# A change to a kernel

A Trainium2 kernel in raw Bass. Each change is traced through the code before it is run; then its result is given, and at the end why.

## The inputs

The reference program's inputs, by name, type and shape:

~~~text
x: float32 [8, 256, 512]
ctx_2048: float32 [8, 256, 512]
mask_Bx1x2048_fk1: float32 [8, 1, 512]
L0_attn_Wq: float32 [512, 512]
L0_attn_Wk: float32 [512, 512]
L0_attn_Wv: float32 [512, 512]
L0_attn_Wu: float32 [512, 512]
L0_attn_Wo: float32 [512, 512]
L0_xattn_Wq: float32 [256, 256]
L0_xattn_bq: float32 [256]
L0_xattn_Wk: float32 [256, 256]
L0_xattn_bk: float32 [256]
L0_xattn_Wv: float32 [256, 256]
L0_xattn_bv: float32 [256]
L0_ffn_router_weight: float32 [16, 512]
L0_ffn_router_bias: float32 [16]
L0_ffn_gate_up_proj: float32 [16, 512, 1024]
L0_ffn_gate_up_proj_bias: float32 [16, 1024]
L0_ffn_down_proj: float32 [16, 512, 512]
L0_ffn_down_proj_bias: float32 [16, 512]
~~~

## The kernel

This version passes the check below. Parts that the changes do not touch are left out, as marked.

~~~python
from contextlib import ExitStack
import concourse.bass as bass
from concourse import mybir
F32 = mybir.dt.float32
F32R = mybir.dt.float32r
BF16 = mybir.dt.bfloat16
I32 = mybir.dt.int32
U32 = mybir.dt.uint32
ALU = mybir.AluOpType
ACT = mybir.ActivationFunctionType
AX = mybir.AxisListType
P = 128
B, L, D = 8, 256, 512
TOK = B * L
NT = TOK // P
KC = D // P
LN_EPS = 1e-5
SPLITS = ((0, 0), (0, 1), (1, 0))
# ... lines 19 to 22 left out
def wait_apart(engine, registers, constant, *waits):
    values = []
    for (_, value), register in zip(waits, registers):
        if not isinstance(value, int):
            engine.reg_mov(register, value)
            value = register
        values.append(value)
    engine.wait_ge(*constant)
    for (semaphore, _), value in zip(waits, values):
        engine.wait_ge(semaphore, value)
def linear_attention(nc, A, x1):
    H, DH = 16, 32
    INV_SCALE = DH ** -0.5
    NG, TPG = 4, 4
    GT = TPG * P
    WQ, WK, WV, WU, WO = range(5)
    with ExitStack() as ctx:
        def sb(name, shape, dt=F32):
            return ctx.enter_context(nc.sbuf_tensor(name, shape, dt))
        def sem(name):
            return ctx.enter_context(nc.semaphore(name))
# ... lines 44 to 54 left out
        ident = sb("ident1", [P, P])
# ... lines 56 to 66 left out
        def bank(name):
            return ctx.enter_context(nc.psum_tensor(name, [P, D], F32))
        ps_q0, ps_k, ps_v, ps_u = bank("ps_q0"), bank("ps_k"), bank("ps_v"), bank("ps_u")
        ps_kv, ps_o, ps_t, ps_w = bank("ps_kv"), bank("ps_o"), bank("ps_t"), bank("ps_w")
        q_banks = [ps_k, ps_v, ps_u, ps_q0]
        w_loaded = [sem("w_loaded_even"), sem("w_loaded_odd")]
# ... lines 73 to 76 left out
        xT_hi = sem("xT_hi")
        xT_lo = sem("xT_lo")
# ... lines 79 to 81 left out
        k_kept, v_kept, u_kept = sem("k_kept"), sem("v_kept"), sem("u_kept")
# ... lines 83 to 86 left out
        y_made, y_added, y_stats, y_moments, y_rstd, x1_made = (
            sem("y_made"), sem("y_added"), sem("y_stats"), sem("y_moments"), sem("y_rstd"), sem("x1_made"))
# ... lines 89 to 107 left out
        def _(pool):
# ... lines 109 to 125 left out
            def gate(t, slot):
# ... lines 127 to 253 left out
        def _(dve):
            held = spare_registers(dve, "held1", 1)
# ... lines 256 to 331 left out
        def _(pe):
            def q_block(g, m, first):
# ... lines 334 to 340 left out
                for wi, xi in SPLITS:
                    for c in range(KC):
                        mm = nc.tensor.matmul(q_banks[m][:], w_split[:, WQ, wi, c, m * P:(m + 1) * P],
# ... lines 344 to 346 left out
            def project(g, i, w, first):
# ... lines 348 to 358 left out
                for wi, xi in SPLITS:
                    for c in range(KC):
                        mm = nc.tensor.matmul(out[:], xT_split[:, xi, c, i * P:(i + 1) * P],
# ... lines 362 to 364 left out
            def kv(b, slot):
# ... lines 366 to 369 left out
                for c in range(KC):
                    for i in range(2):
                        mm = nc.tensor.matmul(ps_kv[:, c * P:(c + 1) * P], k_sb[:, slot + i, c * P:(c + 1) * P],
                                              v_sb[:, slot + i, c * P:(c + 1) * P], start=(i == 0), stop=(i == 1))
                mm.then_inc(kv_made, 1)
            def attend(g, i, o_bank, first):
# ... lines 376 to 386 left out
                for c in range(KC):
                    mm = nc.tensor.matmul(o_bank[:, c * P:(c + 1) * P], qT[:, c, i * P:(i + 1) * P],
                                          kv_sb[:, c, :], start=True, stop=True)
                mm.then_inc(o_made, 1)
            def transpose_o(t):
# ... lines 392 to 394 left out
                for c in range(KC):
                    mm = nc.tensor.transpose(ps_t[:, c * P:(c + 1) * P], o_sb[:, c * P:(c + 1) * P], ident[:])
                mm.then_inc(t_made, 1)
            def project_out(t):
# ... lines 399 to 404 left out
                for wi, oi in SPLITS:
                    for c in range(KC):
                        mm = nc.tensor.matmul(ps_w[:], oT_split[:, oi, c, :], w_split[:, WO, wi, c, :],
# ... lines 408 to 453 left out
def cross_attention(nc, A, S, x):
    H, DH, C, T = 16, 16, 2 * P, D
    NQ, HQ, NC = 4, 4, T // P
    PENALTY = 4e6
    ROWS_A, ROWS_B = 6 * DH + 9, 6 * DH + 12
# ... lines 459 to 461 left out
    with ExitStack() as ctx:
        def sb(name, shape, dt=F32):
            return ctx.enter_context(nc.sbuf_tensor(name, shape, dt))
        def sem(name):
            return ctx.enter_context(nc.semaphore(name))
# ... lines 467 to 471 left out
        ident = sb("ident2", [P, P])
# ... lines 473 to 500 left out
        ps_a = [ctx.enter_context(nc.psum_tensor(f"ps_a{i}", [P, 2, T], F32)) for i in range(2)]
        ps_b = [ctx.enter_context(nc.psum_tensor(f"ps_b{i}", [P, T], F32)) for i in range(2)]
        ps_pv = ctx.enter_context(nc.psum_tensor("ps_pv", [P, T], F32))
        ps_misc = ctx.enter_context(nc.psum_tensor("ps_misc", [P, T], F32))
# ... lines 505 to 531 left out
        def _(sp):
            held = spare_registers(sp, "held2", 1)
            def wait(semaphore, value):
# ... lines 535 to 550 left out
            def load_stack(b, q, first):
# ... lines 552 to 554 left out
                for qk, stack in ((0, q_stack), (1, k_stack)):
# ... lines 556 to 558 left out
                    for n in (3, 2, 1):
                        dst = stack[at_row:at_row + n * DH, heads, :].rearrange("r h t -> r (h t)")
# ... lines 561 to 604 left out
            for r, i in enumerate((0, 1, 2, 3, 3, 3, 4, 4, 5)):
                if r == 0:
                    wait(rows_made, 6)
                sp.dma_start(S["rows_q"][:, r, :], row_parts[:, i, :]).then_inc(rows_stored, 16)
            for r, i in enumerate((6, 6, 6, 0, 1, 2, 0, 1, 0, 6, 6, 6)):
                sp.dma_start(S["rows_k"][:, r, :], row_parts[:, i, :]).then_inc(rows_stored, 16)
            wait(rows_stored, 16 * 21)
            for i in range(4):
                store_parts(0, i)
            wait(v_staged, 2)
# ... lines 615 to 646 left out
            def inputs_after(b):
                wait(v_staged, 2 * b + 4)
# ... lines 649 to 662 left out
            wait(x2_stored, 16 * B)
        @block.gpsimd
        def _(pool):
# ... lines 666 to 668 left out
            def split(b, i):
                k, s = 4 * b + i, i % 2
                pool.wait_ge(part1, k + 1)
                nc.gpsimd.tensor_tensor(rest[:, s], full[:, s], parts[:, s, 0], ALU.subtract).then_inc(rest1, 1)
                pool.wait_ge(part2, k + 1)
                nc.gpsimd.tensor_tensor(parts[:, s, 2], rest[:, s], parts[:, s, 1], ALU.subtract).then_inc(part3, 1)
            def finish_heads(b):
                pool.wait_ge(out_loaded, 80 * b + 80)
                nc.gpsimd.tensor_tensor(inv_sb[:], inv_sb[:], mask_out[:].unsqueeze(1).to_broadcast([P, 2, T]),
                                        ALU.mult).then_inc(attn_scaled, 1)
                pool.wait_ge(attn_scaled, b + 1)
                nc.gpsimd.tensor_tensor(num_sb[:], num_sb[:], inv_sb[:], ALU.mult).then_inc(attn_masked, 1)
# ... lines 681 to 703 left out
        def _(act):
# ... lines 705 to 712 left out
            def keep_o(b, q, first):
# ... lines 714 to 716 left out
                nc.scalar.activation(o_sb[:, q % 2], ps_pv[:], ACT.Copy).then_inc(o_kept, 1)
# ... lines 718 to 730 left out
        def _(dve):
            held = spare_registers(dve, "held2", 1)
            def row_split(src, j, k):
                nc.vector.tensor_copy(row_parts[:, j], src[:]).then_inc(mask_step, 1)
                dve.wait_ge(mask_step, k + 1)
                nc.vector.tensor_tensor(rest_rows[:], src[:], row_parts[:, j], ALU.subtract).then_inc(mask_step, 1)
# ... lines 737 to 739 left out
                nc.vector.tensor_tensor(row_parts[:, j + 2], rest_rows[:], row_parts[:, j + 1],
                                        ALU.subtract).then_inc(rows_made, 1)
            dve.wait_ge(consts_loaded, 96)
            nc.vector.memset(row_parts[:, 6], 1.0).then_inc(rows_made, 1)
            nc.vector.tensor_scalar(pen_rows[:], m_rows[:], -1.0, PENALTY, ALU.add, ALU.mult).then_inc(mask_step, 1)
# ... lines 745 to 756 left out
            def keep_max(m):
                dve.wait_ge(misc_made, m + 1)
                nc.vector.tensor_scalar(neg_max[:], ps_misc[0:HQ * NC, 0:P], -1.0, None, ALU.mult).then_inc(misc_kept, 1)
            def cut_max(k, m, first=False):
# ... lines 761 to 765 left out
                nc.vector.tensor_tensor(neg_rest[:], neg_max[:], neg_parts[:, 0], ALU.subtract).then_inc(max_step, 1)
# ... lines 767 to 769 left out
                nc.vector.tensor_tensor(neg_parts[:, 2], neg_rest[:], neg_parts[:, 1],
                                        ALU.subtract).then_inc(max_ready, 1)
            def keep_qk(b, i, m, first=False):
# ... lines 773 to 778 left out
                nc.vector.scalar_tensor_tensor(full[:, s], ps_misc[:], bias_qk[:, s, i // 2:i // 2 + 1], mask_in[:],
                                               ALU.add, ALU.mult).then_inc(misc_kept, 1)
# ... lines 781 to 787 left out
            def stage_v(b, i, m, first=False):
# ... lines 789 to 795 left out
                nc.vector.tensor_copy(mask_now[:, 2 * i:2 * i + 2],
                                      mask_col[:, bass.ds(b, 1), 2 * i:2 * i + 2].squeeze(1)).then_inc(v_staged, 1)
            def fill_v(b, first=False):
# ... lines 799 to 801 left out
                for c in range(NC):
                    nc.vector.tensor_scalar(v_aug[:, c, :, 0:DH], v_stage[:, c].rearrange("p (h d) -> p h d", h=H),
                                            mask_now[:, c:c + 1], None, ALU.mult).then_inc(v_filled, 1)
# ... lines 805 to 807 left out
            def moments(b):
                dve.wait_ge(attn_masked, b + 1)
                nc.vector.tensor_tensor(num_sb[:], num_sb[:], x[:, bass.ds(2 * b, 2), :], ALU.add).then_inc(y_added, 1)
# ... lines 811 to 813 left out
                wait_apart(dve, held, (consts_set, 2), (y_stats, 4 * b + 2))
# ... lines 815 to 817 left out
                nc.vector.tensor_scalar(mean_var[:, :, 1], mean_var[:, :, 1], LN_EPS, None, ALU.add).then_inc(
# ... lines 819 to 877 left out
        def _(pe):
            def scores_max(k, b, q, c, i, first=False):
# ... lines 880 to 883 left out
                for j in range(2):
                    h = HQ * q + 2 * i + j
                    mm = nc.tensor.matmul(ps_a[i][:, j], q_stack[0:ROWS_A, h, c * P:(c + 1) * P],
                                          k_stack[0:ROWS_A, h, :], start=True, stop=True)
                mm.then_inc(a_made[i], 1)
# ... lines 889 to 897 left out
            def values(b, q, c, first):
# ... lines 899 to 905 left out
                for g in range(HQ):
                    mm = nc.tensor.matmul(ps_pv[32 * g:32 * g + 32, :], v_aug[:, c, HQ * q + g, :],
                                          probs[:, c % 2, g], start=(c == 0), stop=(c == NC - 1))
                mm.then_inc(pv_made, 1)
# ... lines 910 to 912 left out
            def project_qk(b, i, m, first=False):
# ... lines 914 to 917 left out
                for c in range(2):
                    rhs = ctx_sb[:, c] if s else x[:, bass.ds(2 * b + c, 1), :].squeeze(1)
                    mm = nc.tensor.matmul(ps_misc[:], w2[:, s, c, o * P:(o + 1) * P], rhs,
                                          start=(c == 0), stop=(c == 1))
                mm.then_inc(misc_made, 1)
            def project_v(b, i, m):
                free_misc(m, False)
                for j in range(2):
                    sc = 2 * i + j
                    for c in range(2):
                        mm = nc.tensor.matmul(ps_misc[:, j * C:(j + 1) * C], ctx_sb[:, c, sc * P:(sc + 1) * P],
                                              w2[:, 2, c, :], start=(c == 0), stop=(c == 1))
                mm.then_inc(misc_made, 1)
            def transpose_max(m, par, k):
# ... lines 932 to 934 left out
                nc.tensor.transpose(ps_misc[0:HQ * NC, 0:P], row_max[:, par].rearrange("p h c -> p (h c)"),
                                    ident[:]).then_inc(misc_made, 1)
# ... lines 937 to 972 left out
                            if s in (1, 2, 5, 6):
                                i = (1, 2, 5, 6).index(s)
                                project_qk(b + 1, i, m + (1, 2, 4, 5)[i])
                            elif s in (9, 10):
                                project_v(b + 1, s - 9, m + s - 2)
            batch(0, True, False)
            with pe.Fori(1, B - 1) as b:
                batch(b, False, False)
# ... lines 981 to 990 stand in the diff
        def sem(name):
            return ctx.enter_context(nc.semaphore(name))
        rw = sb("rw", [P, KC, E_])
        rb = sb("rb", [P, E_])
        ident = sb("ident3", [P, P])
        before = sb("before", [P, P])
        ones = sb("ones3", [P, P])
        iota_p = sb("iota_p", [P, 1])
        iota_f = sb("iota_f", [P, P])
        xT = sb("xT3", [P, 2, KC, P])
# ... lines 1001 to 1012 stand in the diff
        n_tiles = sb("n_tiles", [P, E_])
# ... lines 1014 to 1025 stand in the diff
        payload = sb("payload", [P, 2, K_TOP, 2, TILES])
        empty = sb("empty", [P, TILES])
# ... lines 1028 to 1035 stand in the diff
        ps_s = ctx.enter_context(nc.psum_tensor("ps_s", [P, D], F32))
        loaded, set_ = sem("loaded3"), sem("set3")
        x_turned, x_kept, logit_made = sem("x_turned"), sem("x_kept"), sem("logit_made")
        step = sem("route_step")
        gap_made, exp_made = sem("gap_made"), sem("exp_made")
        sel_made, rank_made = sem("sel_made"), sem("rank_made")
        onehot_made, spread_done = sem("onehot_made"), sem("spread_done")
        dummy_stored, acc_stored = sem("dummy_stored"), sem("acc_stored")
        block = ctx.enter_context(nc.Block())
        @block.sync
        def _(sp):
            sp.dma_start(rw[:], A["router_w"]).then_inc(loaded, 16)
            sp.dma_start(rb[:], A["router_b"].to_broadcast([P, E_])).then_inc(loaded, 16)
            sp.dma_start(ident[:], A["ident"]).then_inc(loaded, 16)
# ... lines 1050 to 1059 stand in the diff
        def _(pool):
# ... lines 1061 to 1066 stand in the diff
                act.wait_ge(x_turned, t + 1)
                if t >= 2:
# ... lines 1069 to 1074 stand in the diff
        def _(dve):
            done = [0]
            def chain(instruction):
                done[0] += 1
                instruction.then_inc(step, 1)
                dve.wait_ge(step, done[0])
            dve.wait_ge(loaded, 96)
            dve.wait_ge(set_, 3)
            for t in range(NT):
                dve.wait_ge(logit_made, t + 1)
            chain(nc.vector.tensor_tensor(logits[:], ps_l[:, 0:NT * E_].rearrange("p (t e) -> p t e", t=NT),
                                          rb[:].unsqueeze(1).to_broadcast([P, NT, E_]), ALU.add))
            for t in range(NT):
                last = nc.vector.max(top[:, t], logits[:, t])
            chain(last)
            for t in range(NT):
                last = nc.vector.max_index(top_i[:, t], top[:, t], logits[:, t])
            nc.vector.tensor_tensor(gap[:], top[:, :, 0:K_TOP], top[:, :, 0:1].to_broadcast([P, NT, K_TOP]),
# ... lines 1093 to 1100 stand in the diff
            nc.vector.tensor_scalar(token1[:], iota_f[:, 0:NT], float(P), iota_p[:, 0:1], ALU.mult,
                                    ALU.add).then_inc(sel_made, 1)
            dve.wait_ge(exp_made, 1)
            chain(nc.vector.tensor_reduce(total[:], share[:], AX.X, ALU.add))
            chain(nc.vector.reciprocal(total[:], total[:]))
            chain(nc.vector.tensor_tensor(share[:], share[:], total[:].unsqueeze(2).to_broadcast([P, NT, K_TOP]),
                                          ALU.mult))
            dve.wait_ge(rank_made, 1)
            chain(nc.vector.tensor_copy(base[:], ps_r[:, NT * E_:(NT + 1) * E_]))
            chain(nc.vector.scalar_tensor_tensor(over[:], iota_f[:, 0:E_].unsqueeze(1).to_broadcast([P, E_, E_]),
                                                 float(P), base[:].unsqueeze(2).to_broadcast([P, E_, E_]),
# ... lines 1112 to 1131 left out
            for t in range(NT):
# ... lines 1133 to 1135 left out
                nc.vector.tensor_tensor(in_tile[:, s], iota_f[:].unsqueeze(1).to_broadcast([P, K_TOP, P]),
                                        lo_f[:, kk].unsqueeze(2).to_broadcast([P, K_TOP, P]), ALU.is_equal)
                chain(nc.vector.tensor_tensor(of_tile[:, s], iota_f[:, 0:TILES].unsqueeze(1).to_broadcast(
                    [P, K_TOP, TILES]), hi_f[:, kk].unsqueeze(2).to_broadcast([P, K_TOP, TILES]), ALU.is_equal))
                nc.vector.tensor_scalar(payload[:, s, :, 0], of_tile[:, s], token1[:, t:t + 1], None, ALU.mult)
                nc.vector.tensor_tensor(payload[:, s, :, 1], of_tile[:, s], share[:, t].unsqueeze(2).to_broadcast(
                    [P, K_TOP, TILES]), ALU.mult).then_inc(onehot_made, 1)
            chain(nc.vector.tensor_tensor(past[:], tile_end[0:1].unsqueeze(1).to_broadcast([1, TILES, E_]),
                                          iota_f[0:1, 0:TILES].unsqueeze(2).to_broadcast([1, TILES, E_]), ALU.is_le))
            chain(nc.vector.tensor_reduce(expert_f[:], past[:], AX.X, ALU.add))
# ... lines 1146 to 1151 stand in the diff
            chain(nc.vector.tensor_scalar(iota_p[:], iota_p[:], float(DUMMY + 1), None, ALU.add))
            chain(nc.vector.tensor_scalar(empty[:], empty[:], iota_p[:, 0:1], -1.0, ALU.mult, ALU.add))
            chain(nc.vector.tensor_tensor(tok_f[:], ps_s[:, 0:TILES], empty[:], ALU.add))
            chain(nc.vector.tensor_copy(G["token"][:], tok_f[:]))
            chain(nc.vector.tensor_copy(G["weight"][:], ps_s[:, TILES:2 * TILES]))
        @block.tensor
        def _(pe):
            pe.wait_ge(loaded, 96)
            def turn(t):
                if t >= 2:
                    pe.wait_ge(x_kept, t - 1)
                for c in range(KC):
                    mm = nc.tensor.transpose(ps_t[t % 2][:, c * P:(c + 1) * P], x[:, t, c * P:(c + 1) * P], ident[:])
                mm.then_inc(x_turned, 1)
            turn(0)
            for t in range(NT):
# ... lines 1168 to 1170 left out
                for c in range(KC):
                    mm = nc.tensor.matmul(ps_l[:, t * E_:(t + 1) * E_], xT[:, t % 2, c], rw[:, c, :],
                                          start=(c == 0), stop=(c == KC - 1))
                mm.then_inc(logit_made, 1)
            pe.wait_ge(sel_made, 1)
            nc.tensor.matmul(ps_r[:, 0:NT * E_], before[:], sel[:].rearrange("p t e -> p (t e)"),
                             start=True, stop=False, skip_group_check=True)
            nc.tensor.matmul(ps_r[:, 0:NT * E_], ones[:], sofar[:, 0:NT].rearrange("p t e -> p (t e)"),
                             start=False, stop=True, skip_group_check=True)
            nc.tensor.matmul(ps_r[:, NT * E_:(NT + 1) * E_], ones[:], sofar[:, NT], start=False, stop=True,
                             skip_group_check=True).then_inc(rank_made, 1)
            for t in range(NT):
                pe.wait_ge(onehot_made, t + 1)
                for k in range(K_TOP):
                    mm = nc.tensor.matmul(ps_s[:, 0:2 * TILES], in_tile[:, t % 2, k],
# ... lines 1186 to 1392 stand in the diff
            return ctx.enter_context(nc.sbuf_tensor(name, shape, dt))
        def sem(name):
            return ctx.enter_context(nc.semaphore(name))
        G4 = 4
        NG = NT // G4
        acc = sb("acc_sb", [P, NT, D])
        res = sb("res_sb", [P, NT, D])
        stats = sb("stats5", [P, NT, 6])
# ... lines 1401 to 1403 left out
        loaded = [sem(f"acc_loaded{i}") for i in range(NG)]
# ... lines 1405 to 1409 left out
        def _(sp):
            for g in range(NG):
                sp.dma_start(acc[:, G4 * g:G4 * g + G4], S["acc"][G4 * g * P:G4 * (g + 1) * P, :].rearrange(
                    "(t p) d -> p t d", p=P)).then_inc(loaded[g], 16)
# ... lines 1414 to 1428 left out
        def _(dve):
            def moments_of(g):
                dve.wait_ge(loaded[g], 16)
                for t in range(G4 * g, G4 * g + G4):
                    nc.vector.bn_stats(stats[:, t], acc[:, t]).then_inc(stats_made, 1)
# ... lines 1434 to 1438 left out
                nc.vector.tensor_scalar(mean_var[:, ts, 1], mean_var[:, ts, 1], LN_EPS, None, ALU.add).then_inc(
                    var_eps, 1)
            def apply(g):
                dve.wait_ge(rstd_made, g + 1)
                for t in range(G4 * g, G4 * g + G4):
                    nc.vector.tensor_scalar(res[:, t], acc[:, t], mean_var[:, t, 0:1], rstd[:, t:t + 1],
                                            ALU.subtract, ALU.mult).then_inc(normed, 1)
# ... lines 1446 to 1450 left out
SCRATCH = {
# ... lines 1452 to 1457 left out
    "x2": ([TOK + P, D], F32),
    "acc": ([TOK + P, D], F32),
}
def decoder_layer(nc, A, out):
    S = {name: nc.dram_tensor(f"scratch_{name}", shape, dt).ap() for name, (shape, dt) in SCRATCH.items()}
    with ExitStack() as ctx:
        def sb(name, shape, dt):
            return ctx.enter_context(nc.sbuf_tensor(name, shape, dt))
        G = {
# ... lines 1467 to 1472 stand in the diff
        with ExitStack() as keep:
# ... lines 1474 to 1481 stand in the diff
           L0_ffn_router_weight, L0_ffn_router_bias, L0_ffn_gate_up_proj, L0_ffn_gate_up_proj_bias,
           L0_ffn_down_proj, L0_ffn_down_proj_bias):
    import numpy as np
    import concourse.bacc as bacc
    from concourse.bass_utils import run_bass_kernel_spmd
    def rows_in(w):
        w = np.asarray(w)
        return w.reshape(-1, P, w.shape[-1]).transpose(1, 0, 2)
    tokens = np.asarray(x).reshape(TOK, D)
    mask = np.asarray(mask_Bx1x2048_fk1).reshape(B, D)
    gate_up, down = np.asarray(L0_ffn_gate_up_proj), np.asarray(L0_ffn_down_proj)
    gate_up_b = np.asarray(L0_ffn_gate_up_proj_bias)
    arrays = {
# ... lines 1495 to 1512 left out
        "iota_f": np.tile(np.arange(P, dtype=np.float32), (P, 1)),
# ... lines 1514 to 1523 left out
~~~

## The check

Each version is built for the chip and then run in the instruction-level simulator with its race detector on. The run must end, and the outputs must be finite and agree with the reference within bounds. A version can fail by a data race, a semaphore race, a deadlock, NaN or inf, wrong values, a read of memory that it has not written, or a refusal by the build. The simulator fills memory that was never written with NaN and refuses most reads of bytes that still belong to an earlier tile. The race detector takes semaphore waits and drains, with what follows from them, as order. Queue order serves between TensorE's matmuls and transposes, except in the row-tile case below; on another engine it does not order a compute instruction's write after an earlier compute instruction's read, whatever the distance. It also counts as data races, when nothing orders them, two engines on one PSUM bank and 32-partition quadrant, reads included; two matmuls from different row tiles of one tiling mode into one bank and quadrant; and two Pool instructions in which different Q7 cores both read or both write the same 16 partitions, the cores being counted from each operand's start partition. A wait on an engine's compute instruction covers its earlier compute instructions. Most reads of SBUF or PSUM bytes last written under another tensor's name are refused, padding included.

## Change 1, to the kernel above

~~~diff
--- before.py
+++ after.py
@@ -981,10 +981,10 @@
             batch(B - 1, False, True)
             values(B - 1, NQ - 1, NC - 1, False)
 E_, K_TOP = 16, 4
-TILES = TOK * K_TOP // P + E_
+TILES = (TOK * K_TOP + E_ * (P - 1)) // P
 DUMMY = TOK
-def route(nc, A, S, x, G):
-    W = NT * K_TOP
+def route(nc, A, S, x, G, W):
+    NP = NT * K_TOP
     with ExitStack() as ctx:
         def sb(name, shape, dt=F32):
             return ctx.enter_context(nc.sbuf_tensor(name, shape, dt))
@@ -1001,12 +1001,12 @@
         logits = sb("logits", [P, NT, E_])
         top = sb("top", [P, NT, 8])
         top_i = sb("top_i", [P, NT, 8], U32)
-        top_f = sb("top_f", [P, W])
+        top_f = sb("top_f", [P, NP])
         gap = sb("gap", [P, NT, K_TOP])
         share = sb("share", [P, NT, K_TOP])
         total = sb("total", [P, NT])
-        chosen = sb("chosen", [P, W, E_])
-        picked = sb("picked", [P, W, E_])
+        chosen = sb("chosen", [P, NP, E_])
+        picked = sb("picked", [P, NP, E_])
         sel = sb("sel", [P, NT, E_])
         sofar = sb("sofar", [P, NT + 1, E_])
         over = sb("over", [P, E_, E_])
@@ -1014,12 +1014,12 @@
         tile_end = sb("tile_end", [P, E_])
         base = sb("base", [P, E_])
         place = sb("place", [P, NT, E_])
-        slot = sb("slot", [P, W])
-        slot_i = sb("slot_i", [P, W], I32)
-        hi_i = sb("hi_i", [P, W], I32)
-        lo_i = sb("lo_i", [P, W], I32)
-        hi_f = sb("hi_f", [P, W])
-        lo_f = sb("lo_f", [P, W])
+        slot = sb("slot", [P, NP])
+        slot_i = sb("slot_i", [P, NP], I32)
+        hi_i = sb("hi_i", [P, NP], I32)
+        lo_i = sb("lo_i", [P, NP], I32)
+        hi_f = sb("hi_f", [P, NP])
+        lo_f = sb("lo_f", [P, NP])
         token1 = sb("token1", [P, NT])
         in_tile = sb("in_tile", [P, 2, K_TOP, P])
         of_tile = sb("of_tile", [P, 2, K_TOP, TILES])
@@ -1028,8 +1028,8 @@
         tok_f = sb("tok_f", [P, TILES])
         past = sb("past", [1, TILES, E_])
         expert_f = sb("expert_f", [1, TILES])
-        expert_i = sb("expert_i", [1, TILES], I32)
-        zero = sb("zero3", [P, D])
+        new_f = sb("new_f", [1, TILES])
+        zero = sb("zero3", [P, P])
         ps_t = [ctx.enter_context(nc.psum_tensor(f"ps_t{i}", [P, D], F32)) for i in range(2)]
         ps_l = ctx.enter_context(nc.psum_tensor("ps_l", [P, D], F32))
         ps_r = ctx.enter_context(nc.psum_tensor("ps_r", [P, D], F32))
@@ -1050,10 +1050,18 @@
             sp.dma_start(before[:], A["before"]).then_inc(loaded, 16)
             sp.dma_start(iota_p[:], A["iota_p"]).then_inc(loaded, 16)
             sp.dma_start(iota_f[:], A["iota_f"]).then_inc(loaded, 16)
+            load_weights(sp, A, W, 0)
+            load_biases(sp, A, W, 0, 0)
+            load_biases(sp, A, W, 1, 1)
+            sp.dma_start(W["ident"][:], A["ident"]).then_inc(W["small_loaded"][1], 16)
             sp.dma_start(S["acc"][0:TOK, :].rearrange("(t p) d -> p t d", p=P), x[:]).then_inc(acc_stored, 16)
             sp.wait_ge(set_, 3)
-            sp.dma_start(S["x2"][TOK:TOK + P, :], zero[:]).then_inc(dummy_stored, 16)
-            sp.dma_start(S["acc"][TOK:TOK + P, :], zero[:]).then_inc(dummy_stored, 16)
+            zeros = zero[:].unsqueeze(1).to_broadcast([P, KC, P])
+            sp.dma_start(S["x2"][TOK:TOK + P, :].rearrange("p (c d) -> p c d", c=KC), zeros).then_inc(dummy_stored, 16)
+            sp.dma_start(S["acc"][TOK:TOK + P, :].rearrange("p (c d) -> p c d", c=KC), zeros).then_inc(dummy_stored, 16)
+            sp.wait_ge(W["hi"], 3)
+            sp.wait_ge(W["lo"], 3)
+            load_weights(sp, A, W, 1)
             sp.wait_ge(dummy_stored, 32)
             sp.wait_ge(acc_stored, 16)
         @block.gpsimd
@@ -1061,6 +1069,8 @@
             nc.gpsimd.memset(ones[:], 1.0).then_inc(set_, 1)
             nc.gpsimd.memset(zero[:], 0.0).then_inc(set_, 1)
             nc.gpsimd.memset(sofar[:, 0], 0.0).then_inc(set_, 1)
+            for k in range(3):
+                split_lo(nc, pool, W, 0, 0, k)
         @block.scalar
         def _(act):
             for t in range(NT):
@@ -1069,6 +1079,8 @@
                     act.wait_ge(logit_made, t - 1)
                 nc.scalar.activation(xT[:, t % 2], ps_t[t % 2][:].rearrange("p (c t) -> p c t", c=KC),
                                      ACT.Copy).then_inc(x_kept, 1)
+            for k in range(3):
+                split_hi(nc, act, W, 0, 0, k)
             act.wait_ge(gap_made, 1)
             nc.scalar.activation(share[:], gap[:], ACT.Exp).then_inc(exp_made, 1)
         @block.vector
@@ -1093,8 +1105,8 @@
                                     ALU.subtract).then_inc(gap_made, 1)
             chain(last)
             chain(nc.vector.tensor_copy(top_f[:].rearrange("p (t k) -> p t k", t=NT), top_i[:, :, 0:K_TOP]))
-            chain(nc.vector.tensor_tensor(chosen[:], iota_f[:, 0:E_].unsqueeze(1).to_broadcast([P, W, E_]),
-                                          top_f[:].unsqueeze(2).to_broadcast([P, W, E_]), ALU.is_equal))
+            chain(nc.vector.tensor_tensor(chosen[:], iota_f[:, 0:E_].unsqueeze(1).to_broadcast([P, NP, E_]),
+                                          top_f[:].unsqueeze(2).to_broadcast([P, NP, E_]), ALU.is_equal))
             chain(nc.vector.tensor_reduce(sel[:], chosen[:].rearrange("p (t k) e -> p t e k", k=K_TOP), AX.X, ALU.add))
             for t in range(NT):
                 chain(nc.vector.tensor_tensor(sofar[:, t + 1], sofar[:, t], sel[:, t], ALU.add))
@@ -1146,6 +1158,10 @@
             chain(nc.vector.tensor_scalar(expert_f[:], expert_f[:], float(E_ - 1), None, ALU.min))
             chain(nc.vector.tensor_copy(G["expert"][:], expert_f[:]))
             chain(nc.vector.tensor_scalar(G["parity"][:], G["expert"][:], 1, None, ALU.bitwise_and))
+            chain(nc.vector.memset(new_f[:], 1.0))
+            chain(nc.vector.tensor_tensor(new_f[:, 1:], expert_f[:, 1:], expert_f[:, :-1], ALU.not_equal))
+            chain(nc.vector.scalar_tensor_tensor(new_f[:], expert_f[:], float(E_ - 1), new_f[:], ALU.is_lt, ALU.mult))
+            chain(nc.vector.tensor_copy(G["new"][:], new_f[:]))
             chain(nc.vector.tensor_scalar(G["last_tile"][:], tile_end[0:1], -1.0, None, ALU.add))
             dve.wait_ge(spread_done, NT)
             chain(nc.vector.tensor_scalar(empty[:], ps_s[:, 0:TILES], 0.0, None, ALU.is_equal))
@@ -1186,207 +1202,270 @@
                                           payload[:, t % 2, k].rearrange("p a t -> p (a t)"),
                                           start=(t == 0 and k == 0), stop=(t == NT - 1 and k == K_TOP - 1))
                 mm.then_inc(spread_done, 1)
-def experts(nc, A, S, G):
+def weight_buffers(nc, ctx):
+    def sb(name, shape, dt=F32):
+        return ctx.enter_context(nc.sbuf_tensor(name, shape, dt))
+    def sem(name):
+        return ctx.enter_context(nc.semaphore(name))
+    return {
+        "raw": sb("we_raw", [P, 3, KC, D]),
+        "split": sb("we_split", [P, 2, 3, 2, KC, D], F32R),
+        "bias": sb("we_bias", [P, 2, 3 * D]),
+        "ident": sb("ident4", [P, P]),
+        "loaded": sem("we_loaded"), "hi": sem("we_hi"), "lo": sem("we_lo"),
+        "small_loaded": [sem("be_loaded0"), sem("be_loaded1")],
+    }
+def load_weights(sp, A, W, e):
+    sp.dma_start(W["raw"][:], A["w_expert"][e] if isinstance(e, int) else
+                 A["w_expert"][bass.ds(e, 1)].squeeze(0)).then_inc(W["loaded"], 16)
+def load_biases(sp, A, W, e, s):
+    sp.dma_start(W["bias"][:, s], (A["b_expert"][e:e + 1] if isinstance(e, int) else
+                                   A["b_expert"][bass.ds(e, 1)]).to_broadcast([P, 3 * D])).then_inc(
+        W["small_loaded"][s], 16)
+def split_hi(nc, act, W, e, slot, k):
+    dst = W["split"][:, bass.ds(slot, 1), k, 0].squeeze(1)
+    act.wait_ge(W["loaded"], 16 * e + 16)
+    nc.scalar.activation(dst, W["raw"][:, k], ACT.Copy).then_inc(W["hi"], 1)
+def split_lo(nc, pool, W, e, slot, k):
+    hi, lo = (W["split"][:, bass.ds(slot, 1), k, part].squeeze(1) for part in range(2))
+    pool.wait_ge(W["hi"], 3 * e + k + 1)
+    nc.gpsimd.tensor_tensor(lo, W["raw"][:, k], hi, ALU.subtract).then_inc(W["lo"], 1)
+def experts(nc, A, S, G, W):
     U = 4
-    F = 3 * D
     LIMIT, ALPHA = 7.0, 1.702
+    GATE, UP, DOWN = range(3)
     with ExitStack() as ctx:
         def sb(name, shape, dt=F32):
             return ctx.enter_context(nc.sbuf_tensor(name, shape, dt))
         def sem(name):
             return ctx.enter_context(nc.semaphore(name))
-        ident = sb("ident4", [P, P])
+        ident, w, bias = W["ident"], W["split"], W["bias"]
         zero_row = sb("zero_row", [P, 1])
-        w = sb("w_expert", [P, 2, 3, KC, D])
-        bias = sb("bias_expert", [P, 2, F])
-        rows_at = [sb(f"rows_at{i}", [P, 1], U32) for i in range(U)]
+        from_rows = [sb(f"from_rows{i}", [P, 1], U32) for i in range(U)]
+        to_rows = sb("to_rows", [P, 1], U32)
         x_rows = [sb(f"x_rows{i}", [P, D]) for i in range(U)]
-        xT = sb("xT4", [P, 2, KC, P])
+        xT = sb("xT4", [P, 2, 2, KC, P], F32R)
         gate = sb("gate", [P, D])
         up = sb("up", [P, D])
         sig = sb("sig", [P, D])
         h = sb("h", [P, D])
-        hT = sb("hT", [P, KC, P])
+        hT = sb("hT", [P, 2, KC, P], F32R)
         y = [sb(f"y{i}", [P, D]) for i in range(U)]
         def bank(name):
             return ctx.enter_context(nc.psum_tensor(name, [P, D], F32))
         ps_g, ps_u, ps_x, ps_h, ps_y = bank("ps_g"), bank("ps_u2"), bank("ps_x"), bank("ps_h"), bank("ps_y")
-        w_loaded = [sem("we_loaded0"), sem("we_loaded1")]
-        at_set = sem("at_set")
+        from_set, to_set = sem("from_set"), sem("to_set")
         tables_read = sem("tables_read")
         gathered = [sem(f"gathered{i}") for i in range(U)]
-        x_turned, xT_kept = sem("xe_turned"), sem("xeT_kept")
-        gu_made, g_kept, u_kept = sem("gu_made"), sem("g_kept"), sem("ue_kept")
+        x_turned, xT_hi, xT_lo = sem("xe_turned"), sem("xeT_hi"), sem("xeT_lo")
+        g_made, u_made, g_kept, u_kept = sem("g_made"), sem("ue_made"), sem("g_kept"), sem("ue_kept")
         g_cut, u_cut, gated, sig_made, h_made = sem("g_cut"), sem("u_cut"), sem("gated"), sem("sig_made"), sem("h_made")
-        h_turned, hT_kept = sem("h_turned"), sem("hT_kept")
+        h_turned, hT_hi, hT_lo = sem("h_turned"), sem("hT_hi"), sem("hT_lo")
         y_made, y_biased, y_ready = sem("ye_made"), sem("y_biased"), sem("y_ready")
         added = sem("added")
         block = ctx.enter_context(nc.Block())
         def loop(engine, body):
             for j in range(U):
-                body(j, j, j == 0, False)
-            with engine.Fori(1, TILES // U - 1) as r:
+                body(j, j)
+            with engine.Fori(1, TILES // U) as r:
                 for j in range(U):
-                    body(U * r + j, j, False, False)
-            for j in range(U):
-                body(TILES - U + j, j, False, j == U - 1)
+                    body(U * r + j, j)
+            for i in range(TILES // U * U, TILES):
+                body(i, i % U)
+        def is_at(i, n):
+            return isinstance(i, int) and i == n
+        def below(i, n):
+            return isinstance(i, int) and i < n
         def pick(table, i):
             return table[:, i:i + 1] if isinstance(i, int) else table[:, bass.ds(i, 1)]
+        def four(psum):
+            return psum[:].rearrange("p (c t) -> p c t", c=KC)
         @block.sync
         def _(sp):
-            sp.dma_start(ident[:], A["ident"]).then_inc(w_loaded[1], 16)
-            sp.wait_ge(w_loaded[1], 16)
-            def load(e, s):
-                sp.dma_start(w[:, s], A["w_expert"][e] if isinstance(e, int) else
-                             A["w_expert"][bass.ds(e, 1)].squeeze(0)).then_inc(w_loaded[s], 16)
-                sp.dma_start(bias[:, s], (A["b_expert"][e:e + 1] if isinstance(e, int) else
-                                          A["b_expert"][bass.ds(e, 1)]).to_broadcast([P, F])).then_inc(w_loaded[s], 16)
-            load(0, 0)
-            load(1, 1)
+            def follow(e, s):
+                sp.wait_ge(W["hi"], 3 * e)
+                sp.wait_ge(W["lo"], 3 * e)
+                load_weights(sp, A, W, e)
+                last = sp.value_load(G["last_tile"][:, bass.ds(e - 2, 1)], min_val=0, max_val=TILES - 1)
+                sp.wait_ge(y_biased, last + 1)
+                load_biases(sp, A, W, e, s)
             with sp.Fori(1, E_ // 2) as r:
                 for s in range(2):
-                    e = 2 * r + s
-                    last = sp.value_load(G["last_tile"][:, bass.ds(e - 2, 1)], min_val=0, max_val=TILES - 1)
-                    sp.wait_ge(y_biased, last + 1)
-                    load(e, s)
+                    follow(2 * r + s, s)
         @block.gpsimd
         def _(pool):
             held = spare_registers(pool, "held4", 2)
-            def gather(i, j, first):
-                if not first:
+            def gather(i, j):
+                if not below(i, U):
                     pool.wait_ge(x_turned, i - U + 1)
-                    pool.wait_ge(added, 16 * (i - U + 1))
-                nc.gpsimd.tensor_copy(rows_at[j][:], pick(G["token"], i)).then_inc(at_set, 1)
-                wait_apart(pool, held, (tables_read, 1), (at_set, i + 1))
-                pool.indirect_dma_start(x_rows[j][:], None, S["x2"], bass.IndirectOffsetOnAxis(rows_at[j][:], 0))\
+                nc.gpsimd.tensor_copy(from_rows[j][:], pick(G["token"], i)).then_inc(from_set, 1)
+                wait_apart(pool, held, (tables_read, 1), (from_set, i + 1))
+                pool.indirect_dma_start(x_rows[j][:], None, S["x2"], bass.IndirectOffsetOnAxis(from_rows[j][:], 0))\
                     .then_inc(gathered[j], 16)
-            def scatter(i, j, first):
-                waits = [(y_ready, i + 1)] + ([] if first else [(added, 16 * i)])
-                wait_apart(pool, held, (tables_read, 1), *waits)
-                pool.indirect_dma_start(S["acc"], bass.IndirectOffsetOnAxis(rows_at[j][:], 0), y[j][:], None,
+            def scatter(i, j):
+                if not is_at(i, 0):
+                    pool.wait_ge(added, 16 * i)
+                nc.gpsimd.tensor_copy(to_rows[:], pick(G["token"], i)).then_inc(to_set, 1)
+                wait_apart(pool, held, (tables_read, 1), (to_set, i + 1), (y_ready, i + 1))
+                pool.indirect_dma_start(S["acc"], bass.IndirectOffsetOnAxis(to_rows[:], 0), y[j][:], None,
                                         compute_op=ALU.add).then_inc(added, 16)
             nc.gpsimd.memset(zero_row[:], 0.0).then_inc(tables_read, 1)
-            for j in range(2):
-                gather(j, j, True)
-            def body(i, j, first, last):
-                if not (isinstance(i, int) and i >= TILES - 2):
-                    gather(i + 2, (j + 2) % U, isinstance(i, int) and i + 2 < U)
-                if not first:
-                    scatter(i - 1, (j - 1) % U, isinstance(i, int) and i == 1)
+            for j in range(3):
+                gather(j, j)
+            def body(i, j):
+                if not (isinstance(i, int) and i >= TILES - 3):
+                    gather(i + 3, (j + 3) % U)
+                if not below(i, 2):
+                    scatter(i - 2, (j - 2) % U)
+                new = pool.value_load(pick(G["new"], i), min_val=0, max_val=1)
+                with pool.If(new == 1):
+                    e = pool.value_load(pick(G["expert"], i), min_val=0, max_val=E_ - 2)
+                    par = pool.value_load(pick(G["parity"], i), min_val=0, max_val=1)
+                    for k in range(3):
+                        split_lo(nc, pool, W, e + 1, 1 - par, k)
             loop(pool, body)
-            scatter(TILES - 1, U - 1, False)
+            scatter(TILES - 2, (TILES - 2) % U)
+            scatter(TILES - 1, (TILES - 1) % U)
             pool.wait_ge(added, 16 * TILES)
         @block.scalar
         def _(act):
-            def body(i, j, first, last):
-                def turn(ii, jj, free):
-                    act.wait_ge(x_turned, ii + 1)
-                    if not free:
-                        act.wait_ge(gu_made, ii - 1)
-                    nc.scalar.activation(xT[:, jj % 2], ps_x[:].rearrange("p (c t) -> p c t", c=KC),
-                                         ACT.Copy).then_inc(xT_kept, 1)
-                if first:
-                    turn(0, 0, True)
-                if not last:
-                    turn(i + 1, j + 1, isinstance(i, int) and i == 0)
-                if not first:
-                    act.wait_ge(h_turned, i)
-                    if not (isinstance(i, int) and i == 1):
-                        act.wait_ge(y_made, i - 1)
-                    nc.scalar.activation(hT[:], ps_h[:].rearrange("p (c t) -> p c t", c=KC), ACT.Copy)\
-                        .then_inc(hT_kept, 1)
+            def x_hi(i, j):
+                act.wait_ge(x_turned, i + 1)
+                if not below(i, 2):
+                    act.wait_ge(u_made, i - 1)
+                nc.scalar.activation(xT[:, j % 2, 0], four(ps_x), ACT.Copy).then_inc(xT_hi, 1)
+            def h_hi(i):
+                act.wait_ge(h_turned, i + 1)
+                if not is_at(i, 0):
+                    act.wait_ge(y_made, i)
+                nc.scalar.activation(hT[:, 0], four(ps_h), ACT.Copy).then_inc(hT_hi, 1)
+            def split_next(i, new, k):
+                with act.If(new == 1):
+                    e = act.value_load(pick(G["expert"], i), min_val=0, max_val=E_ - 2)
+                    par = act.value_load(pick(G["parity"], i), min_val=0, max_val=1)
+                    if not is_at(i, 0):
+                        act.wait_ge(y_made if k == DOWN else u_made, i)
+                    split_hi(nc, act, W, e + 1, 1 - par, k)
+            x_hi(0, 0)
+            def body(i, j):
+                if not is_at(i, 0):
+                    h_hi(i - 1)
                 act.wait_ge(g_cut, i + 1)
-                if not first:
+                if not is_at(i, 0):
                     act.wait_ge(h_made, i)
                 nc.scalar.activation(sig[:], gate[:], ACT.Sigmoid, scale=ALPHA).then_inc(sig_made, 1)
+                new = act.value_load(pick(G["new"], i), min_val=0, max_val=1)
+                split_next(i, new, GATE)
+                if not is_at(i, TILES - 1):
+                    x_hi(i + 1, j + 1)
+                split_next(i, new, UP)
+                split_next(i, new, DOWN)
             loop(act, body)
-            act.wait_ge(h_turned, TILES)
-            act.wait_ge(y_made, TILES - 1)
-            nc.scalar.activation(hT[:], ps_h[:].rearrange("p (c t) -> p c t", c=KC), ACT.Copy).then_inc(hT_kept, 1)
+            h_hi(TILES - 1)
         @block.vector
         def _(dve):
+            def x_lo(i, j):
+                dve.wait_ge(xT_hi, i + 1)
+                nc.vector.tensor_tensor(xT[:, j % 2, 1], four(ps_x), xT[:, j % 2, 0], ALU.subtract).then_inc(xT_lo, 1)
+            def h_lo(i):
+                dve.wait_ge(hT_hi, i + 1)
+                nc.vector.tensor_tensor(hT[:, 1], four(ps_h), hT[:, 0], ALU.subtract).then_inc(hT_lo, 1)
             def biases(i):
                 par = dve.value_load(pick(G["parity"], i), min_val=0, max_val=1)
                 return lambda k: bias[:, bass.ds(par, 1), k * D:(k + 1) * D].squeeze(1)
-            def finish(i, j, first):
+            def finish(i, j):
                 b = biases(i)
                 dve.wait_ge(y_made, i + 1)
-                if not (isinstance(i, int) and i < U - 1):
+                if not below(i, U - 1):
                     dve.wait_ge(added, 16 * (i - U + 2))
-                nc.vector.tensor_tensor(y[j][:], ps_y[:], b(2), ALU.add).then_inc(y_biased, 1)
+                nc.vector.tensor_tensor(y[j][:], ps_y[:], b(DOWN), ALU.add).then_inc(y_biased, 1)
                 dve.wait_ge(y_biased, i + 1)
                 nc.vector.tensor_scalar(y[j][:], y[j][:], pick(G["weight"], i), None, ALU.mult).then_inc(y_ready, 1)
-            def body(i, j, first, last):
+            x_lo(0, 0)
+            def body(i, j):
+                if not (below(i, 2)):
+                    finish(i - 2, (j - 2) % U)
                 b = biases(i)
-                dve.wait_ge(gu_made, i + 1)
-                if not first:
+                dve.wait_ge(g_made, i + 1)
+                if not is_at(i, 0):
                     dve.wait_ge(h_made, i)
-                nc.vector.tensor_tensor(gate[:], ps_g[:], b(0), ALU.add).then_inc(g_kept, 1)
-                nc.vector.tensor_tensor(up[:], ps_u[:], b(1), ALU.add).then_inc(u_kept, 1)
+                nc.vector.tensor_tensor(gate[:], ps_g[:], b(GATE), ALU.add).then_inc(g_kept, 1)
                 dve.wait_ge(g_kept, i + 1)
                 nc.vector.tensor_scalar(gate[:], gate[:], LIMIT, None, ALU.min).then_inc(g_cut, 1)
+                if not is_at(i, 0):
+                    h_lo(i - 1)
+                dve.wait_ge(u_made, i + 1)
+                nc.vector.tensor_tensor(up[:], ps_u[:], b(UP), ALU.add).then_inc(u_kept, 1)
                 dve.wait_ge(u_kept, i + 1)
                 nc.vector.tensor_scalar(up[:], up[:], LIMIT, -LIMIT, ALU.min, ALU.max).then_inc(u_cut, 1)
+                if not is_at(i, TILES - 1):
+                    x_lo(i + 1, j + 1)
                 dve.wait_ge(u_cut, i + 1)
+                dve.wait_ge(g_cut, i + 1)
                 nc.vector.scalar_tensor_tensor(up[:], up[:], 1.0, gate[:], ALU.add, ALU.mult).then_inc(gated, 1)
                 dve.wait_ge(gated, i + 1)
                 dve.wait_ge(sig_made, i + 1)
-                if not first:
+                if not is_at(i, 0):
                     dve.wait_ge(h_turned, i)
                 nc.vector.tensor_tensor(h[:], up[:], sig[:], ALU.mult).then_inc(h_made, 1)
-                if not first:
-                    finish(i - 1, (j - 1) % U, False)
+                if not is_at(i, 0):
+                    finish(i - 1, (j - 1) % U)
             loop(dve, body)
-            finish(TILES - 1, U - 1, False)
+            h_lo(TILES - 1)
+            finish(TILES - 1, (TILES - 1) % U)
         @block.tensor
         def _(pe):
-            pe.wait_ge(w_loaded[1], 16)
-            def turn(i, j):
+            def transposes(out, rows):
+                for c in range(KC):
+                    mm = nc.tensor.transpose(out[:, c * P:(c + 1) * P], rows[:, c * P:(c + 1) * P], ident[:])
+                return mm
+            def turn_x(i, j):
                 pe.wait_ge(gathered[j], 16 // U * (i - j) + 16)
-                if not (isinstance(i, int) and i == 0):
-                    pe.wait_ge(xT_kept, i)
-                for c in range(KC):
-                    mm = nc.tensor.transpose(ps_x[:, c * P:(c + 1) * P], x_rows[j][:, c * P:(c + 1) * P], ident[:])
-                mm.then_inc(x_turned, 1)
-            def weights(i):
+                if not is_at(i, 0):
+                    pe.wait_ge(xT_lo, i)
+                transposes(ps_x, x_rows[j]).then_inc(x_turned, 1)
+            def turn_h(i):
+                pe.wait_ge(h_made, i + 1)
+                if not is_at(i, 0):
+                    pe.wait_ge(hT_lo, i)
+                transposes(ps_h, h).then_inc(h_turned, 1)
+            def products(out, left, par, k):
+                passes = [(c, a, b) for c in range(KC) for a, b in SPLITS]
+                for n, (c, a, b) in enumerate(passes):
+                    mm = nc.tensor.matmul(out[:], left[:, a, c], w[:, bass.ds(par, 1), k, b, c].squeeze(1),
+                                          start=(n == 0), stop=(n == len(passes) - 1))
+                return mm
+            def down(i):
+                par = pe.value_load(pick(G["parity"], i), min_val=0, max_val=1)
+                pe.wait_ge(hT_lo, i + 1)
+                if not is_at(i, 0):
+                    pe.wait_ge(y_biased, i)
+                products(ps_y, hT, par, DOWN).then_inc(y_made, 1)
+            pe.wait_ge(W["small_loaded"][0], 16)
+            pe.wait_ge(W["small_loaded"][1], 32)
+            turn_x(0, 0)
+            def body(i, j):
                 e = pe.value_load(pick(G["expert"], i), min_val=0, max_val=E_ - 1)
                 par = pe.value_load(pick(G["parity"], i), min_val=0, max_val=1)
-                return e, par
-            def down(i, first):
-                pe.wait_ge(h_made, i + 1)
-                if not first:
-                    pe.wait_ge(hT_kept, i)
-                for c in range(KC):
-                    mm = nc.tensor.transpose(ps_h[:, c * P:(c + 1) * P], h[:, c * P:(c + 1) * P], ident[:])
-                mm.then_inc(h_turned, 1)
-                par = pe.value_load(pick(G["parity"], i), min_val=0, max_val=1)
-                pe.wait_ge(hT_kept, i + 1)
-                if not first:
-                    pe.wait_ge(y_biased, i)
-                for c in range(KC):
-                    mm = nc.tensor.matmul(ps_y[:], hT[:, c], w[:, bass.ds(par, 1), 2, c].squeeze(1),
-                                          start=(c == 0), stop=(c == KC - 1))
-                mm.then_inc(y_made, 1)
-            turn(0, 0)
-            def body(i, j, first, last):
-                e, par = weights(i)
-                pe.wait_ge(w_loaded[0], e // 2 * 32 + 32)
-                pe.wait_ge(w_loaded[1], (e + 1) // 2 * 32 + 16)
-                pe.wait_ge(xT_kept, i + 1)
-                if not first:
+                pe.wait_ge(W["hi"], 3 * e + 3)
+                pe.wait_ge(W["lo"], 3 * e + 3)
+                pe.wait_ge(W["small_loaded"][0], e // 2 * 16 + 16)
+                pe.wait_ge(W["small_loaded"][1], (e + 1) // 2 * 16 + 16)
+                pe.wait_ge(xT_lo, i + 1)
+                if not is_at(i, 0):
                     pe.wait_ge(g_kept, i)
+                products(ps_g, xT[:, j % 2], par, GATE).then_inc(g_made, 1)
+                if not is_at(i, 0):
+                    turn_h(i - 1)
                     pe.wait_ge(u_kept, i)
-                for k, out in ((0, ps_g), (1, ps_u)):
-                    for c in range(KC):
-                        mm = nc.tensor.matmul(out[:], xT[:, j % 2, c], w[:, bass.ds(par, 1), k, c].squeeze(1),
-                                              start=(c == 0), stop=(c == KC - 1))
-                mm.then_inc(gu_made, 1)
-                if not last:
-                    turn(i + 1, (j + 1) % U)
-                if not first:
-                    down(i - 1, isinstance(i, int) and i == 1)
+                products(ps_u, xT[:, j % 2], par, UP).then_inc(u_made, 1)
+                if not is_at(i, TILES - 1):
+                    turn_x(i + 1, (j + 1) % U)
+                if not is_at(i, 0):
+                    down(i - 1)
             loop(pe, body)
-            down(TILES - 1, False)
+            turn_h(TILES - 1)
+            down(TILES - 1)
 def last_norm(nc, S, out):
     with ExitStack() as ctx:
         def sb(name, shape, dt=F32):
@@ -1467,6 +1546,7 @@
             "token": sb("slot_token", [P, TILES], U32),
             "weight": sb("slot_weight", [P, TILES], F32),
             "expert": sb("tile_expert", [1, TILES], I32),
+            "new": sb("tile_new", [1, TILES], I32),
             "parity": sb("tile_parity", [1, TILES], I32),
             "last_tile": sb("expert_last", [1, E_], I32),
         }
@@ -1474,8 +1554,9 @@
             x = keep.enter_context(nc.sbuf_tensor("x_keep", [P, NT, D], F32))
             linear_attention(nc, A, x)
             cross_attention(nc, A, S, x)
-            route(nc, A, S, x, G)
-        experts(nc, A, S, G)
+            W = weight_buffers(nc, keep)
+            route(nc, A, S, x, G, W)
+            experts(nc, A, S, G, W)
         last_norm(nc, S, out)
 def kernel(x, ctx_2048, mask_Bx1x2048_fk1, L0_attn_Wq, L0_attn_Wk, L0_attn_Wv, L0_attn_Wu, L0_attn_Wo,
            L0_xattn_Wq, L0_xattn_bq, L0_xattn_Wk, L0_xattn_bk, L0_xattn_Wv, L0_xattn_bv,
~~~

### Trace

**Step 1. Hunks in order.**
- `TILES` becomes (8192 + 2032) // 128 = 79. `route` gains `W`, and the old local `W` is renamed `NP` in `top_f`, `chosen`, `picked`, `slot` and others.
- `expert_i` goes, `new_f` arrives, and `zero` shrinks to `[P, P]`.
- Route's sync queue loads expert 0 weights, biases 0 and 1 and `ident4`. It writes the zero rows through a broadcast, then loads weights 1 after `hi` and `lo` reach 3.
- Route's Pool runs `split_lo` and ACT runs `split_hi` for expert 0. DVE computes `G["new"]`.
- `experts` gets split weights, `from_rows`/`to_rows`, split `xT`/`hT`, separate `g_made`/`u_made`, a new `loop`, weight splits under `If`, and a rewritten order on every engine.
- `G` gains `"new"`, and `W` lives in `keep`.

**Step 2. Space.** The sum is close to the limit, so bytes:
- `x_keep` 32768, `we_raw` 24576, `we_split` 98304, `we_bias` 12288, `ident4` 512: 168448.
- `G`: five tables of 316 plus 64 = 1644.
- Route's own tensors: `chosen` and `picked` 8192, `payload` 5056, `past` 5056, `xT` 4096, `in_tile` 4096, `of_tile` 2528, six slot tensors 1536, four `[P,P]` constants 2048, `zero` 512, and the rest about 8.9 KB; near 42000.

The total is about 212100, against the 208 KiB (212992 bytes) that the Trainium skill's SBUF page gives as approximately usable. It fits, with under 1 KiB to spare, padding of the 316-byte rows included. In `experts`, `x_rows` 8192, `xT` 8192, four work tiles 8192, `hT` 4096 and `y` 8192 replace the route tensors: about 207000. PSUM uses five banks in `route` and five in `experts`.

**Step 3. The loop.** 79 // 4 = 19. Static 0..3, then `Fori(1, 19)` gives i = 4..75, then static 76, 77, 78. `body(i, i % U)` gives slots 0, 1, 2. Gathers: 0, 1, 2 ahead, then i + 3 for i ≤ 75, reaching 78. Scatters: i − 2 up to 76, then 77 and 78 after the loop. Every tile is covered once.

**Step 4. Route prefetch.** Can load 1 overwrite `raw` early? `sp.wait_ge(W["hi"], 3)` and `sp.wait_ge(W["lo"], 3)` cover the readers of `raw`. `split_hi` waits `loaded` ≥ 16 and `split_lo` waits `hi` ≥ k + 1. The zero DMAs follow `set_` ≥ 3. Both `new_f` operands sit inside `chain`, so each read follows its writer.

**Step 5. Bias counts.** `small_loaded[1]` receives 16 for bias 1 and 16 for ident, and PE first waits 32. For e = 3, (e + 1) // 2 * 16 + 16 = 48 = bias 1, ident, bias 3. For e = 2, slot 0 asks 32 = bias 0 and 2. These agree. Bias reloads wait `y_biased` ≥ last + 1, which depends on the count of `y_biased` meaning one per tile; step 8 returns to this.

**Step 6. Weight slots.** At the first tile i of expert e, ACT splits e + 1 into slot 1 − par. GATE and UP wait `u_made` ≥ i, and DOWN waits `y_made` ≥ i, so tiles before i have released that slot. PE issues `down(i - 1)` in body i and does not need the split of e + 1 there, so no cycle appears. `follow(e)` waits `hi` and `lo` ≥ 3e.

**Step 7. Pool buffers.** `from_rows[j]` is rewritten after `x_turned` ≥ i − 3, whose turn waited on `gathered[j]`. `to_rows` is rewritten after `added` ≥ 16i, so the earlier scatter is complete. `x_lo(i + 1)` reads `ps_x` after `xT_hi`, and `turn_x` waits `xT_lo`. These close.

**Step 8. DVE body.** It now opens with `if not (below(i, 2)): finish(i - 2, (j - 2) % U)` and still ends with `if not is_at(i, 0): finish(i - 1, (j - 1) % U)`. Does a tile get finished twice?
- i = 0: no finish.
- i = 1: the end runs `finish(0, 0)`. `y_biased` = 1, `y_ready` = 1.
- i = 2: the top runs `finish(0, 0)` again. It waits `y_made` ≥ 1, already true, and `added` is skipped by `below(0, 3)`.
 It writes `y[0]` from `ps_y` and brings `y_biased` to 2. Its `dve.wait_ge(y_biased, i + 1)` asks for 1, already reached by the first finish.
 The in-place `tensor_scalar` on `y[0]` then reads bytes whose write nothing orders. The Trainium skill's Vector engine page states that the DRAIN does not make such a same-engine read-after-write safe.

No condition removes either call, and tile 0 is finished twice on every run.

**Step 9. Other parties to the second finish.** Pool body 2 runs `scatter(0, 0)`, which waits `y_ready` ≥ 1, met by the first finish. Its DMA reads `y[0]` while the second finish writes it. No wait on `added` is made by DVE for i = 0.
PE body 2 runs `down(1)`, which waits `y_biased` ≥ 1, also met by the first finish, plus `hT_lo` ≥ 2 from DVE `h_lo(1)`. That `h_lo(1)` comes after the second finish's instruction in DVE order, so this trip's `ps_y` read is covered. In body 3, `finish(1)` reruns before `h_lo(2)`, likewise covered, so `ps_y` itself is ordered there. The `y[0]` conflicts stand regardless.

**Step 10. Does it hang before that?** Extra increments only release waits early. `y_biased` and `y_ready` run ahead, so bias reloads may also start too soon and scatters may send unfinished rows; both are later effects. `finish` waits on `added` at 16(i − 2), and duplicates ask no more than the first call did. No stall precedes DVE body 2.

**Step 11. Forecast.** The first certain fault is in DVE body 2: the unordered write and read of `y[0]` by the repeated `finish(0, 0)`, beside the scatter DMA's read of `y[0]`. Wrong sums would follow later, but the race detector should meet the data race first. The narrow SBUF margin is the only competitor, and the sum fits.

Verdict before the run: it fails with a data race (chance of passing: 3 in 100).

### Result

The version failed with a data race.

~~~text
RaceCondition: Single-core race (core 0)
WRITE(y0) without proper synchronization with prior op WRITE(y0) which is DVE instruction #1013, but this WRITE is only synchronized with DVE instructions through #1012.
Prior Instruction I-8984 : DVE TensorScalarPtr wait:S[y_biased]>=1 out=[dt.float32@y0_set:[[512, 128], [1, 512]]] in=[dt.float32@y0_set:[[512, 128], [1, 512]], dt.float32@slot_weight_set:[[79, 128], [1, 1]]] op0=AluOpType.mult reverse0=False op1=AluOpType.bypass reverse1=False apply_transpose=False is_tensor_scalar_addr=False is_scalar_tensor_tensor=False is_tensor_tensor_scan=False negate_second_output=False  update:S[y_ready]++1
Current Instruction I-8995 : DVE TensorTensor out=[dt.float32@y0_set:[[512, 128], [1, 512]]] in=[dt.float32@ps_y_set:[[512, 128], [1, 512]], dt.float32@we_bias_set:R[DVE_tmp_9002][[3072, 128], [1, 512]]] op=AluOpType.add  update:S[y_biased]++1
~~~

## Trying a fix

Step 8 found this: I-8984, DVE #1013, is the first `finish(0, 0)` scaling `y0`, and I-8995 is body 2's repeat, ordered only through #1012. One call must go; the closing `finish(TILES - 1, ...)` completes the `i - 1` series, so the new top call is dropped.

~~~diff
--- before.py
+++ after.py
@@ -1384,6 +1384,4 @@
             x_lo(0, 0)
             def body(i, j):
-                if not (below(i, 2)):
-                    finish(i - 2, (j - 2) % U)
                 b = biases(i)
                 dve.wait_ge(g_made, i + 1)
~~~

Tiles 0 to 77 now finish once in bodies 1 to 78 and tile 78 after the loop, so `y_biased` and `y_ready` count tiles again. Reuse of `y[j]` waits `added` for the scatter four tiles back. `finish(i - 1)` needs `down(i - 1)`, whose `hT_lo` comes earlier in the DVE body, so no cycle appears. No space changes. The remaining risk is a fault in the weight prefetch. Chance of passing: 88 in 100.

The patched version passed the check.

The run confirms that dropping the top call cures the fault, and that no second fault shows under the check; it was not run on a chip. No order is added. The patch gives up the call with a lag of two tiles. Keeping that call instead would mean dropping the closing `finish(i - 1, ...)` and adding `finish(TILES - 2, ...)` after the loop; that was not run.

## Why change 1 failed

The rule, from the check's message, is that DVE queue order alone does not order a later write to the same bytes after an earlier one. Before the change each tile had one `finish`, and a `y` buffer was written for a later tile only after an `added` wait whose scatter had followed `y_ready`.

A chip would be harmed by the code's own counting (not run). `scatter(0, 0)` may read `y[0]` while it is being rewritten. The repeat also makes `y_ready` 2, so `scatter(1, 1)` may send `y[1]` before tile 1 is finished. Whether the two DVE writes alone would misorder on a chip is not settled.

The trace in hindsight. Step 8 found the cause by running bodies 1 and 2 by hand.

Step 11 is false in one point: "The first certain fault is in DVE body 2: the unordered write and read of `y[0]`". The pair met first is two writes. The read in the repeated `tensor_scalar` comes one instruction later.

Steps 2, 3 and 5 recount correctly. Step 9's scatter conflict is real in the code, is not reported, and goes away with the repeated call. The patched version's pass shows that space and the build were no obstacle.

To carry over. When a software-pipelined body moves a stage to another lag, list the tile index of every call of that stage over enough trips to pass the largest lag, and in the code after the loop; where the stage is meant to run once per tile, each tile must occur once, or buffer and semaphore counts break.
